# Moving the lower-expert result additions ahead of the last slot pair on the Pool and Vector engines, with a new split of the chunks

A Trainium2 kernel in raw Bass, reviewed for correctness before it was run.

## The reference

~~~python
import numpy as np
import jax
import jax.numpy as jnp
def _softmax(x, axis=-1):
    return jax.nn.softmax(x, axis=axis)
def _gelu(x):
    return jax.nn.gelu(x, approximate=True)
def _silu(x):
    return jax.nn.silu(x)
def _sigmoid(x):
    return jax.nn.sigmoid(x)
def _layernorm(x, axis=-1, eps=1e-05):
    m = jnp.mean(x, axis=axis, keepdims=True)
    v = jnp.var(x, axis=axis, keepdims=True)
    return (x - m) / jnp.sqrt(v + eps)
def _scatter_add(tgt, idx, src, axis=0):
    return tgt.at[idx].add(src)
def _segment_sum(src, seg, n):
    return jax.ops.segment_sum(src, seg, n)
kernel_name = 'mk_seq_preln_d1_jaxref_r8_be46c2'
def setup_inputs(seed: int=0):
    np.random.seed(seed)
    _w = jnp.asarray
    def _L0_attn_setup():
        import jax, jax.numpy as jnp
        import numpy as np
        B, L, D = (8, 256, 128)
        LN_EPS = 1e-05
        WKV_EPS = 1e-08
        def _ln(x, g, b):
            m = x.mean(-1, keepdims=True)
            v = x.var(-1, keepdims=True)
            return (x - m) * jax.lax.rsqrt(v + LN_EPS) * g + b
        def _shift(x):
            return jnp.pad(x, ((0, 0), (1, 0), (0, 0)))[:, :-1]
        def _wkv(k, v, time_decay, time_first):
            ew = jnp.exp(-jnp.exp(time_decay))
            e0 = jnp.exp(time_first + k[:, 0])
            a0 = e0 * v[:, 0]
            b0 = e0
            def step(carry, kv):
                a, b = carry
                kt, vt = kv
                ek = jnp.exp(kt)
                a = ew * a + ek * vt
                b = ew * b + ek
                return ((a, b), a / (b + WKV_EPS))
            xs = (jnp.swapaxes(k[:, 1:], 0, 1), jnp.swapaxes(v[:, 1:], 0, 1))
            _, outs = jax.lax.scan(step, (a0, b0), xs)
            out0 = (a0 / (b0 + WKV_EPS))[:, None]
            return jnp.concatenate([out0, jnp.swapaxes(outs, 0, 1)], axis=1)
        key = jax.random.key(seed)
        ks = jax.random.split(key, 10)
        s = 1.0 / np.sqrt(D)
        def w(k, shape, scale):
            return jax.random.normal(k, shape, jnp.float32) * scale
        return {'x': jax.random.normal(ks[0], (B, L, D), jnp.float32), 'ln1_g': jnp.ones((D,), jnp.float32), 'ln1_b': jnp.zeros((D,), jnp.float32), 'Wk': w(ks[1], (D, D), s), 'Wv': w(ks[2], (D, D), s), 'Wr': w(ks[3], (D, D), s), 'Wo': w(ks[4], (D, D), s), 'time_decay': w(ks[5], (D,), 0.1), 'time_first': w(ks[6], (D,), 0.1), 'mix_k': jnp.full((D,), 0.5, jnp.float32), 'mix_v': jnp.full((D,), 0.5, jnp.float32), 'mix_r': jnp.full((D,), 0.5, jnp.float32), 'ln2_g': jnp.ones((D,), jnp.float32), 'ln2_b': jnp.zeros((D,), jnp.float32), 'Wfk': w(ks[7], (D, 4 * D), s), 'Wfv': w(ks[8], (4 * D, D), 1.0 / np.sqrt(4 * D)), 'Wfr': w(ks[9], (D, D), s)}
    _L0_attn_in = _L0_attn_setup()
    def _L0_ffn_setup():
        import jax, jax.numpy as jnp
        import numpy as np
        TOP_K = 2
        key = jax.random.key(seed)
        k1, k2, k3, k4 = jax.random.split(key, 4)
        B, T, D, H, E = (2, 256, 128, 256, 8)
        x = jax.random.normal(k1, (B, T, D), dtype=jnp.float32)
        w12 = jax.random.normal(k2, (E, 2 * H, D), dtype=jnp.float32) * D ** (-0.5)
        w3 = jax.random.normal(k3, (E, D, H), dtype=jnp.float32) * H ** (-0.5)
        gate_w = jax.random.normal(k4, (E, D), dtype=jnp.float32) * D ** (-0.5)
        return {'x': x, 'w12': w12, 'w3': w3, 'gate_w': gate_w}
    _L0_ffn_in = _L0_ffn_setup()
    _d = {'L0_attn_x': _L0_attn_in['x'], 'L0_attn_ln1_g': _L0_attn_in['ln1_g'], 'L0_attn_ln1_b': _L0_attn_in['ln1_b'], 'L0_attn_Wk': _L0_attn_in['Wk'], 'L0_attn_Wv': _L0_attn_in['Wv'], 'L0_attn_Wr': _L0_attn_in['Wr'], 'L0_attn_Wo': _L0_attn_in['Wo'], 'L0_attn_time_decay': _L0_attn_in['time_decay'], 'L0_attn_time_first': _L0_attn_in['time_first'], 'L0_attn_mix_k': _L0_attn_in['mix_k'], 'L0_attn_mix_v': _L0_attn_in['mix_v'], 'L0_attn_mix_r': _L0_attn_in['mix_r'], 'L0_attn_ln2_g': _L0_attn_in['ln2_g'], 'L0_attn_ln2_b': _L0_attn_in['ln2_b'], 'L0_attn_Wfk': _L0_attn_in['Wfk'], 'L0_attn_Wfv': _L0_attn_in['Wfv'], 'L0_attn_Wfr': _L0_attn_in['Wfr'], 'L0_ffn_w12': _L0_ffn_in['w12'], 'L0_ffn_w3': _L0_ffn_in['w3'], 'L0_ffn_gate_w': _L0_ffn_in['gate_w']}
    _x0 = _d['L0_attn_x']
    _d['L0_attn_x'] = jax.random.normal(jax.random.fold_in(jax.random.key(seed), 1), (16, 256, 128), dtype=_x0.dtype)
    del _x0
    return _d
def reference(L0_attn_x, L0_attn_ln1_g, L0_attn_ln1_b, L0_attn_Wk, L0_attn_Wv, L0_attn_Wr, L0_attn_Wo, L0_attn_time_decay, L0_attn_time_first, L0_attn_mix_k, L0_attn_mix_v, L0_attn_mix_r, L0_attn_ln2_g, L0_attn_ln2_b, L0_attn_Wfk, L0_attn_Wfv, L0_attn_Wfr, L0_ffn_w12, L0_ffn_w3, L0_ffn_gate_w):
    def _L0_attn_ref(x, ln1_g, ln1_b, Wk, Wv, Wr, Wo, time_decay, time_first, mix_k, mix_v, mix_r, ln2_g, ln2_b, Wfk, Wfv, Wfr):
        import jax, jax.numpy as jnp
        import numpy as np
        B, L, D = (8, 256, 128)
        LN_EPS = 1e-05
        WKV_EPS = 1e-08
        def _ln(x, g, b):
            m = x.mean(-1, keepdims=True)
            v = x.var(-1, keepdims=True)
            return (x - m) * jax.lax.rsqrt(v + LN_EPS) * g + b
        def _shift(x):
            return jnp.pad(x, ((0, 0), (1, 0), (0, 0)))[:, :-1]
        def _wkv(k, v, time_decay, time_first):
            ew = jnp.exp(-jnp.exp(time_decay))
            e0 = jnp.exp(time_first + k[:, 0])
            a0 = e0 * v[:, 0]
            b0 = e0
            def step(carry, kv):
                a, b = carry
                kt, vt = kv
                ek = jnp.exp(kt)
                a = ew * a + ek * vt
                b = ew * b + ek
                return ((a, b), a / (b + WKV_EPS))
            xs = (jnp.swapaxes(k[:, 1:], 0, 1), jnp.swapaxes(v[:, 1:], 0, 1))
            _, outs = jax.lax.scan(step, (a0, b0), xs)
            out0 = (a0 / (b0 + WKV_EPS))[:, None]
            return jnp.concatenate([out0, jnp.swapaxes(outs, 0, 1)], axis=1)
        xn = _ln(x, ln1_g, ln1_b)
        xp = _shift(xn)
        k = (xn * mix_k + xp * (1.0 - mix_k)) @ Wk
        v = (xn * mix_v + xp * (1.0 - mix_v)) @ Wv
        r = jax.nn.sigmoid((xn * mix_r + xp * (1.0 - mix_r)) @ Wr)
        wkv = _wkv(k, v, time_decay, time_first)
        x = x + r * wkv @ Wo
        yn = _ln(x, ln2_g, ln2_b)
        yp = _shift(yn)
        kk = jnp.square(jax.nn.relu((0.5 * yn + 0.5 * yp) @ Wfk))
        rr = jax.nn.sigmoid(yn @ Wfr)
        return x + rr * (kk @ Wfv)
    def _L0_ffn_ref(x, w12, w3, gate_w):
        import jax, jax.numpy as jnp
        import numpy as np
        TOP_K = 2
        E = gate_w.shape[0]
        H = w3.shape[-1]
        scores = jnp.einsum('btd,ed->bte', x, gate_w)
        topk_scores, topk_idx = jax.lax.top_k(scores, TOP_K)
        topk_probs = jax.nn.softmax(topk_scores, axis=-1)
        total_probs = jnp.sum(jax.nn.one_hot(topk_idx, E, dtype=topk_probs.dtype) * topk_probs[..., None], axis=-2)
        h12 = jnp.einsum('btd,ehd->bteh', x, w12)
        h1, h2 = (h12[..., :H], h12[..., H:])
        hidden = jax.nn.silu(h1) * h2
        expert_out = jnp.einsum('bteh,edh->bted', hidden, w3)
        y = jnp.sum(total_probs[..., None] * expert_out, axis=-2)
        return y
    x = L0_attn_x
    x = x + _L0_attn_ref(_layernorm(x, axis=-1), L0_attn_ln1_g, L0_attn_ln1_b, L0_attn_Wk, L0_attn_Wv, L0_attn_Wr, L0_attn_Wo, L0_attn_time_decay, L0_attn_time_first, L0_attn_mix_k, L0_attn_mix_v, L0_attn_mix_r, L0_attn_ln2_g, L0_attn_ln2_b, L0_attn_Wfk, L0_attn_Wfv, L0_attn_Wfr)
    x = x + _L0_ffn_ref(_layernorm(x, axis=-1), L0_ffn_w12, L0_ffn_w3, L0_ffn_gate_w)
    return x
_drawn_inputs = setup_inputs
def setup_inputs(seed=0):
    import zlib
    import numpy as np
    out = dict(_drawn_inputs(seed))
    spreads = {'L0_attn_ln1_g': (1.0, 0.2),
     'L0_attn_ln1_b': (0.0, 0.1),
     'L0_attn_mix_k': (0.5, 0.6),
     'L0_attn_mix_v': (0.5, 0.2),
     'L0_attn_mix_r': (0.5, 0.6),
     'L0_attn_ln2_g': (1.0, 0.2),
     'L0_attn_ln2_b': (0.0, 0.1)}
    factors = {'L0_attn_time_decay': 2.895, 'L0_attn_time_first': 200.0}
    for name, (base, spread) in spreads.items():
        noise = np.random.default_rng([zlib.crc32(name.encode()), seed]).standard_normal(out[name].shape)
        drawn = base * np.exp(spread * noise) if base else spread * noise
        out[name] = jnp.asarray(drawn.astype(out[name].dtype))
    for name, factor in factors.items():
        out[name] = (out[name] * factor).astype(out[name].dtype)
    return out
~~~

## The kernel before

This version passed the check below.

Parts that the change does not touch are left out, as marked.

~~~python
import concourse.bass as bass
from concourse import mybir
from concourse.alu_op_type import AluOpType as ALU
from contextlib import ExitStack
F32 = mybir.dt.float32
BF16 = mybir.dt.bfloat16
I32 = mybir.dt.int32
U32 = mybir.dt.uint32
ACT = mybir.ActivationFunctionType
B, L, D = 16, 256, 128
P = 128
TOKENS = B * L
TILES = TOKENS // P
TPC = 4
CT = TPC * P
BPC = CT // L
CHUNKS = TILES // TPC
FFN = 4 * D
FB = FFN // P
E, H = 8, 256
LN_EPS = 1e-5
WKV_EPS = 1e-8
VEC = {n: i for i, n in enumerate(
    ["ln1_g", "ln1_b", "mix_k", "mix_v", "mix_r", "ln2_g", "ln2_b", "time_decay", "time_first"])}
WOFF = {}
# ... lines 26 to 29 left out
WCOLS = _at
TOPK = 2
ROW = D + 2
REGION = TOKENS + P
EW = 2 * H + 2 * D
SLOTS = TOKENS * TOPK // P + E
IDLE = E
RESULTS = TOKENS * TOPK
PAIRS = SLOTS // 2
BUFS = 6
NOWHERE = 2 * RESULTS
def build(nc, x_in, w_in, v_in, experts_in, out):
    ctx = ExitStack()
    with ctx:
        def sb(name, shape, dt=F32):
            return ctx.enter_context(nc.sbuf_tensor(name, shape, dt))
        def bank(name):
            return ctx.enter_context(nc.psum_tensor(name, [P, CT], F32))
        def sem(name):
            return ctx.enter_context(nc.semaphore(name))
# ... lines 50 to 87 left out
        ntile_i = sb("ntile_i", [P, E], I32); ntile = sb("ntile", [P, E]); cum = sb("cum", [P, E])
        ones_e = sb("ones_e", [P, E]); slot_no = sb("slot_no", [P, SLOTS])
        past = sb("past", [P, SLOTS, E]); past_tiles = sb("past_tiles", [P, SLOTS, E])
        slot_e = sb("slot_e", [P, SLOTS]); slot_first = sb("slot_first", [P, SLOTS])
        slot_row = sb("slot_row", [P, SLOTS], I32); slot_w = sb("slot_w", [P, SLOTS], I32)
        pair_slot = sb("pair_slot", [P, BUFS, PAIRS // BUFS]); used = sb("used", [P, TOPK, BUFS, PAIRS // BUFS])
        rounds_used = sb("rounds_used", [P, TOPK, BUFS]); last_scatter = sb("last_scatter", [P, TOPK, BUFS], I32)
        w_exp = sb("w_exp", [P, E * EW])
# ... lines 96 to 103 left out
        rows_d = nc.dram_tensor("rows_d", [E * REGION + IDLE * P, ROW], F32, kind="Internal").ap()
        res_d = nc.dram_tensor("res_d", [RESULTS, D], F32, kind="Internal").ap()
        p_up = [ctx.enter_context(nc.psum_tensor(f"p_up{n}", [P, 2, CT], F32)) for n in range(2)]
# ... lines 107 to 112 left out
        rr_done trr_ready fk_done relu_done kk_ready fv_done ffn_ready x3_ready mix_rest_ready w_mixed
        ln3_stats x3_kept ln3_moments ln3_var ln3_rstd xm_ready xm_T xmT_ready scores_done stored
        pads consts scores_in picking both_ready gap_ready egap_ready
        esum_ready prob1 prob2 chunk_seen_ready seen_ready rank_done spot_ready spots_ready pos_ready rows_copied
        labelled order_known
        dispatched idle_filled pad_filled total_done total_int table_steps table_w table_row table_used
        z1_wait_taken y1_wait_taken experts_in
        xg_T xgT_ready up_done tanh_ready gate_h_ready hid_ready down_done
        yo_ready""".split() + [f"o_in{k}_{c}" for k in range(TOPK) for c in range(CHUNKS)]\
            + ["lower_added", "lower_added_pool", "higher_added"]
        names += [f"{n}{b}" for n in ("xg_loaded", "scattered") for b in range(BUFS)]
        S = {n: sem(n) for n in names}
        def W(n):
            a, b = WOFF[n]
            return w_sb[:, a:b]
        def V(n):
            return vec[:, VEC[n]:VEC[n] + 1]
        def is_last(c):
            return isinstance(c, int) and c == CHUNKS - 1
        def after_dispatched(eng, c):
            if not is_last(c):
                after(eng, "dispatched", 16 * TPC * TOPK * c)
        def after(eng, name, count):
            if isinstance(count, int) and count <= 0:
                return
            eng.wait_ge(S[name], count)
        def upto(count):
            return min(count, CHUNKS) if isinstance(count, int) else count
        LN1_GROUPS = [(0, 1), (1, 2), (2, 5), (5, CHUNKS)]
        def after_ln1(eng, c):
            group = [n for n, (first, last) in enumerate(LN1_GROUPS) if not isinstance(c, int) or first <= c < last][-1]
            eng.wait_ge(S["nm1_ready"], group + 1)
        def tiles(c):
            return slice(c * TPC, (c + 1) * TPC)
        def tiles_of(c):
            return bass.ds(c * TPC, TPC)
        block = ctx.enter_context(nc.Block())
        def pipeline(eng, steps):
            lags = [lag for _, lag in steps]
            first, last = min(lags), CHUNKS - 1 + max(lags)
            lo, hi = max(lags) + 1, CHUNKS - 1 + min(lags)
            def turn(i):
                for step, lag in steps:
                    if not isinstance(i, int) or 0 <= i - lag < CHUNKS:
                        step(i - lag)
            for i in range(first, lo):
                turn(i)
            with eng.Fori(lo, hi + 1) as i:
                turn(i)
            for i in range(hi + 1, last + 1):
                turn(i)
        def rounds(eng, steps, first_round):
            lags = [lag for _, lag in steps]
            last_round = (PAIRS - 1 + min(lags) - (BUFS - 1)) // BUFS
            def turn(r, u):
                for step, lag in steps:
                    if not isinstance(r, int) or 0 <= r * BUFS + u - lag < PAIRS:
                        off, place = divmod(u - lag, BUFS)
                        step(r * BUFS + (u - lag), r + off, place)
            for i in range(min(lags), first_round * BUFS):
                turn(i // BUFS, i % BUFS)
            with eng.Fori(first_round, last_round + 1) as r:
                for u in range(BUFS):
                    turn(r, u)
            for i in range((last_round + 1) * BUFS, PAIRS + max(lags)):
                turn(i // BUFS, i % BUFS)
        def fill_pads(eng, experts):
            for e in experts:
                n = eng.value_load(total_i[0:1, e:e + 1], min_val=0, max_val=TOKENS)
                eng.dma_start(rows_d[bass.ds(n + e * REGION, P), :], pad[:, :]).then_inc(S["pad_filled"], 16)
        DVE_CHUNKS = 5
        def add_result(eng, k, c, done):
            eng.wait_ge(S[f"o_in{k}_{c}"], 16)
            eng.tensor_tensor(x_all[:, tiles(c), :], x_all[:, tiles(c), :], o_all[:, k, tiles(c), :],
                              ALU.add).then_inc(S[done], 1)
        @block.sync
        def _(sp):
            sp.dma_start(x_all[:, 0:TPC, :], x_in[:, 0:TPC, :]).then_inc(S["x_first"], 16)
            sp.dma_start(x_all[:, TPC:2 * TPC, :], x_in[:, TPC:2 * TPC, :]).then_inc(S["x_second"], 16)
            sp.dma_start(x_all[:, 2 * TPC:, :], x_in[:, 2 * TPC:, :]).then_inc(S["x_rest"], 16)
            def keep(c):
                after(sp, "x3_ready", c + 1)
                sp.dma_start(x_all[:, tiles_of(c), :], x3[:, :, :]).then_inc(S["x3_kept"], 16)
            pipeline(sp, [(keep, 0)])
            sp.wait_ge(S["total_int"], 1)
            sp.wait_ge(S["pads"], 3)
            fill_pads(sp, range(0, E, 2))
            def first_rows(q):
                return [nc.values_load(slot_row[0:1, bass.ds(q * 2 + n, 1)], engines=(mybir.EngineType.SP,),
                                       min_val=0, max_val=E * REGION + (IDLE - 1) * P) for n in range(2)]
            sp.wait_ge(S["table_row"], 1)
            early = [first_rows(q) for q in range(2)]
            sp.wait_ge(S["pad_filled"], 16 * E)
            sp.wait_ge(S["idle_filled"], 16)
            sp.wait_ge(S["dispatched"], 16 * TILES * TOPK)
            def load(q, r, u):
                first_row = early[q] if isinstance(q, int) and q < len(early) else first_rows(q)
                after(sp, "yo_ready", q - BUFS + 1)
                for n in range(2):
                    sp.dma_start(xg[u][:, n, :], rows_d[bass.ds(first_row[n], P), :]).then_inc(S[f"xg_loaded{u}"], 16)
            rounds(sp, [(load, 0)], 1)
            sp.wait_ge(S["table_used"], 1)
            for k in range(TOPK):
                written = [nc.values_load(last_scatter[0:1, k, u:u + 1], engines=(mybir.EngineType.SP,), min_val=32,
                                          max_val=32 * PAIRS // BUFS) for u in range(BUFS)]
                for u in range(BUFS):
                    sp.wait_ge(S[f"scattered{u}"], written[u])
                res_v = res_d[k * TOKENS:(k + 1) * TOKENS, :].rearrange("(p t) d -> p t d", p=P)
                for c in range(CHUNKS):
                    sp.dma_start(o_all[:, k, tiles(c), :], res_v[:, tiles(c), :]).then_inc(S[f"o_in{k}_{c}"], 16)
        @block.gpsimd
        def _(pool):
            pool.memset(ident[:, :], 0.0).then_inc(S["zeroed"], 1)
            pool.memset(neg_half[:, :, :], -0.5).then_inc(S["halves"], 1)
            pool.memset(xn[:, :, 0:1], 0.0)
            pool.memset(yn[:, :, 0:1], 0.0)
            pool.memset(decay[:, :], 0.0).then_inc(S["zeroed"], 1)
            pool.wait_ge(S["zeroed"], 2)
            pool.affine_select(out=ident[:, :], in_=ident[:, :], compare_op=ALU.not_equal, fill=1.0, base=0,
                               pattern=[[-1, P]], channel_multiplier=1).then_inc(S["ident_ready"], 1)
            pool.memset(ones[:, :], 1.0).then_inc(S["consts"], 1)
            pool.memset(tri[:, :], 1.0).then_inc(S["consts"], 1)
            pool.memset(pad[:, :], 0.0).then_inc(S["pads"], 1)
            pool.wait_ge(S["pads"], 1)
            pool.memset(pad[:, D:D + 1].bitcast(I32), NOWHERE).then_inc(S["pads"], 1)
            pool.memset(ones_e[:, :], 1.0).then_inc(S["consts"], 1)
            pool.wait_ge(S["consts"], 2)
            pool.affine_select(out=tri[:, :], in_=tri[:, :], compare_op=ALU.is_gt, fill=0.0, base=0,
                               pattern=[[1, P]], channel_multiplier=-1).then_inc(S["consts"], 1)
            small = dict(channel_multiplier=0, allow_small_or_imprecise_dtypes=True)
            pool.iota(rev[:, :, :], pattern=[[0, TPC], [-1, E]], base=E, **small).then_inc(S["consts"], 1)
            pool.iota(region[:, :, :], pattern=[[0, TPC], [REGION, E]], base=0, **small).then_inc(S["consts"], 1)
            pool.iota(slot_no[:, :], pattern=[[1, SLOTS]], base=0, **small).then_inc(S["consts"], 1)
            pool.iota(pair_slot[:, :, :], pattern=[[2, BUFS], [2 * BUFS, PAIRS // BUFS]], base=0, **small)\
                .then_inc(S["consts"], 1)
            pool.iota(token_no[:, :], pattern=[[1, TILES]], base=0, channel_multiplier=TILES,
# ... lines 249 to 252 left out
            def ln1_power(n):
                first, last = LN1_GROUPS[n]
                part = slice(first * TPC, last * TPC)
                pool.wait_ge(S["ln1_var"], last)
                pool.tensor_tensor(rs1[:, :, part], var1[:, :, part], neg_half[:, :, part], ALU.pow).then_inc(S["ln1_rstd"], 1)
                pool.wait_ge(S["ln1_rstd"], n + 1)
                pool.tensor_tensor(nm1[:, :, part], rs1[:, :, part],
                                   neg1[:, part].rearrange("p (o t) -> p o t", o=1).to_broadcast([P, 2, (last - first) * TPC]),
                                   ALU.mult).then_inc(S["nm1_ready"], 1)
            for n in range(len(LN1_GROUPS) - 1):
                ln1_power(n)
            def last_ln1_power(c):
                if isinstance(c, int) and c == 0:
                    ln1_power(len(LN1_GROUPS) - 1)
            def ln2_power(c):
                after(pool, "ln2_var", c + 1)
                after(pool, "z2_ready", c)
                pool.tensor_tensor(rs2[:, :], var2[:, :], neg_half[:, 0, 0:TPC], ALU.pow).then_inc(S["ln2_rstd"], 1)
                after(pool, "ln2_rstd", c + 1)
                pool.tensor_tensor(nm2[:, :], rs2[:, :], neg2[:, :], ALU.mult).then_inc(S["nm2_ready"], 1)
            def add_residual(c):
                after(pool, "x2_ready", c + 1)
                pool.tensor_tensor(x_all[:, tiles_of(c), :], x_all[:, tiles_of(c), :], x2[:, :, :], ALU.add)\
                    .then_inc(S["res_ready"], 1)
            def gate_sums(c):
                after(pool, "gate_r1", c + 1)
                after(pool, "num_ready", c + 1)
                after(pool, "rw_ready", c)
                pool.tensor_tensor(gated[:, :], tr[:, :], num[:, :], ALU.mult).then_inc(S["gated_ready"], 1)
            def add_ffn(c):
                after(pool, "ffn_ready", c + 1)
                after(pool, "res_ready", c + 1)
                after(pool, "x3_kept", 16 * c)
                after(pool, "xm_ready", c)
                pool.tensor_tensor(x3[:, :, :], ffn[:, :].rearrange("p (t d) -> p t d", t=TPC),
                                   x_all[:, tiles_of(c), :], ALU.add).then_inc(S["x3_ready"], 1)
            def shift_sum(c):
                after(pool, "yn_ready", c + 1)
                after(pool, "fk_done", FB * c)
                pool.tensor_tensor(ysum[:, :, :], yn[:, :, 1:L + 1], yn[:, :, 0:L], ALU.add)\
                    .then_inc(S["ysum_ready"], 1)
            def ln3_power(c):
                after(pool, "ln3_var", c + 1)
                after(pool, "xm_ready", c)
                pool.tensor_tensor(rs3[:, :], var3[:, :], neg_half[:, 0, 0:TPC], ALU.pow).then_inc(S["ln3_rstd"], 1)
            def dispatch(c, tiles):
                if 0 in tiles:
                    after(pool, "rows_copied", c + 1)
                    after(pool, "labelled", c + 1)
                    after(pool, "prob2", c + 1)
                    after(pool, "pos_ready", c + 1)
                for t in tiles:
                    for k in range(TOPK):
                        row = pos_of[is_last(c)][:, k, t:t + 1]
                        pool.indirect_dma_start(
                            out=rows_d[:, :], out_offset=bass.IndirectOffsetOnAxis(ap=row, axis=0),
                            in_=rows_of[is_last(c)][:, t, k, :], in_offset=None, bounds_check=c + E * REGION, oob_is_err=False)\
                            .then_inc(S["dispatched"], 16)
            def dispatch_first(c):
                dispatch(c, [0, 1])
            def dispatch_second(c):
                dispatch(c, [2, 3])
            pipeline(pool, [(add_ffn, 3), (shift_sum, 2), (add_residual, 2), (ln3_power, 3), (last_ln1_power, 2),
                            (dispatch_first, 4), (ln2_power, 1), (dispatch_second, 4), (gate_sums, 0)])
            def scatter(q, r, u):
                after(pool, "yo_ready", q + 1)
                for n in range(2):
                    row = result_row[u][:, n:n + 1]
                    pool.indirect_dma_start(
                        out=res_d[:, :], out_offset=bass.IndirectOffsetOnAxis(ap=row, axis=0),
                        in_=yo[u][:, n, :], in_offset=None, bounds_check=q + RESULTS, oob_is_err=False)\
                        .then_inc(S[f"scattered{u}"], 16)
            rounds(pool, [(scatter, 0)], 0)
            pool.wait_ge(S["x3_kept"], 16 * CHUNKS)
            for c in range(DVE_CHUNKS, CHUNKS):
                add_result(pool, 0, c, "lower_added_pool")
            for u in range(BUFS):
                pool.wait_ge(S[f"scattered{u}"], 32 * PAIRS // BUFS)
        @block.scalar
        def _(act):
            act.dma_start(vec[:, :], v_in).then_inc(S["vecs_in"], 16)
            act.dma_start(w_sb[:, :], w_in).then_inc(S["weights_in"], 16)
            act.dma_start(w_exp[:, :], experts_in).then_inc(S["experts_in"], 16)
            act.wait_ge(S["pads"], 3)
            act.dma_start(rows_d[E * REGION:, :].rearrange("(k p) w -> p k w", p=P),
                          pad[:, :].rearrange("p (o w) -> p o w", o=1).to_broadcast([P, IDLE, ROW])).then_inc(S["idle_filled"], 16)
            act.wait_ge(S["vecs_in"], 16)
            act.activation(ew[:, 0:1], V("time_decay"), ACT.Exp).then_inc(S["ew_ready"], 1)
            act.wait_ge(S["ew_ready"], 1)
            act.activation(ew[:, 1:2], ew[:, 0:1], ACT.Exp, scale=-1.0).then_inc(S["ew2_ready"], 1)
            act.wait_ge(S["zeroed"], 2)
            act.wait_ge(S["ew2_ready"], 1)
            dv = decay[:, :].rearrange("p (b l) -> p b l", b=BPC)
            act.activation(dv[:, :, 1:L], dv[:, :, 1:L], ACT.Identity, bias=ew[:, 1:2]).then_inc(S["decay_ready"], 1)
            mix = vec[:, VEC["mix_k"]:VEC["mix_k"] + 3]
            act.activation(rest_mix[:, :], mix, ACT.Copy, scale=-1.0, bias=1.0).then_inc(S["mix_rest_ready"], 1)
            act.wait_ge(S["mix_rest_ready"], 1)
            act.wait_ge(S["weights_in"], 16)
            for n, w in enumerate(["Wk", "Wv", "Wr"]):
                act.activation(w_mix[:, n, 0, :], W(w), ACT.Copy, scale=mix[:, n:n + 1])
                act.activation(w_mix[:, n, 1, :], W(w), ACT.Copy, scale=rest_mix[:, n:n + 1]).then_inc(S["w_mixed"], 1)
            act.activation(wfv_half[:, :], W("Wfv"), ACT.Copy, scale=0.5).then_inc(S["w_mixed"], 1)
            def normed_x(c):
                after(act, "z1_T", c + 1)
                after(act, "r_done", c)
                act.activation(xn[:, :, 1:L + 1], p_tr[:, :].rearrange("p (b l) -> p b l", b=BPC), ACT.Identity,
                               bias=V("ln1_b"), scale=V("ln1_g")).then_inc(S["xn_ready"], 1)
            def first_apply(c):
                after_ln1(act, c)
                after(act, "z1_T", c)
                after(act, "z1_wait_taken", c)
                act.activation(z1_wait[:, :], V("mix_k"), ACT.Copy).then_inc(S["z1_wait_taken"], 1)
                for t in range(TPC):
                    xt = x_all[:, bass.ds(c * TPC + t, 1), :].rearrange("p o d -> p (o d)")
                    last = act.activation(z1[:, t, :], xt, ACT.Identity, scale=rs1[:, 1, bass.ds(c * TPC + t, 1)],
                                          bias=nm1[:, 1, bass.ds(c * TPC + t, 1)])
                last.then_inc(S["z1_ready"], 1)
            def first_norm(c):
                after_ln1(act, c)
                after(act, "x2_ready", c)
                after(act, "y1_wait_taken", c)
                act.activation(y1_wait[:, :], V("mix_k"), ACT.Copy).then_inc(S["y1_wait_taken"], 1)
                for t in range(TPC):
                    xt = x_all[:, bass.ds(c * TPC + t, 1), :].rearrange("p o d -> p (o d)")
                    last = act.activation(y1[:, t, :], xt, ACT.Identity, scale=rs1[:, 0, bass.ds(c * TPC + t, 1)],
                                          bias=nm1[:, 0, bass.ds(c * TPC + t, 1)])
                last.then_inc(S["y1_ready"], 1)
            def second_apply(c):
                after(act, "nm2_ready", c + 1)
                after(act, "z2_T", c)
                for t in range(TPC):
                    last = act.activation(z2[:, t, :], x2[:, t, :], ACT.Identity, scale=rs2[:, t:t + 1],
                                          bias=nm2[:, t:t + 1])
                last.then_inc(S["z2_ready"], 1)
            def exps(c):
                after(act, "k_done", c + 1)
                after(act, "den_ready", c)
                pk = p_k[:, :].rearrange("p (b l) -> p b l", b=BPC)
                act.activation(ek[:, :, 0:1], pk[:, :, 0:1], ACT.Exp, bias=V("time_first"))
                act.activation(ek[:, :, 1:L], pk[:, :, 1:L], ACT.Exp).then_inc(S["exp_done"], 1)
# ... lines 393 to 408 left out
            def relu(f):
                def step(c):
                    after(act, "fv_done", FB * (c - 1) + f + 1)
                    after(act, "fk_done", FB * c + f + 1)
                    act.activation(hr[:, f, :], p_h[f % 2][:, :], ACT.Relu, scale=0.5).then_inc(S["relu_done"], 1)
                return step
            def square(f):
                def step(c):
                    after(act, "relu_done", FB * c + f + 1)
                    act.activation(kk[:, f, :], hr[:, f, :], ACT.Square).then_inc(S["kk_ready"], 1)
                return step
            def normed_m(c):
                after(act, "xm_T", c + 1)
# ... lines 422 to 455 left out
            rounds(act, [(turned_rows, -1), (tanh, 0), (expert_weights, -2)], 1)
            for c in range(CHUNKS):
                act.wait_ge(S["higher_added"], c + 1)
                act.dma_start(out[:, tiles(c), :], x_all[:, tiles(c), :]).then_inc(S["stored"], 16)
            act.wait_ge(S["stored"], 16 * CHUNKS)
        @block.tensor
        def _(pe):
# ... lines 463 to 474 left out
            def turn_x(c):
                after(pe, "z1_ready", c + 1)
                after(pe, "xmT_ready", c - 3)
                if isinstance(c, int):
                    after(pe, "yn_ready", c - 2)
                    after(pe, "xn_ready", c)
                turn_tiles(z1, "z1_T")
            def project(n, p_out, done, guards):
                def step(c):
# ... lines 484 to 488 left out
                    pe.matmul(o, w_mix[:, n, 1, :], xn[:, :, 0:L], start=False, stop=True).then_inc(S[done], 1)
                return step
            k_in = project(0, p_k, "k_done", lambda c: [("exp_done", c)])
            v_in = project(1, p_v, "v_done", lambda c: [("ekv_ready", c)])
# ... lines 493 to 500 left out
            def turn_y(c):
                after(pe, "z2_ready", c + 1)
                after(pe, "xn_ready", upto(c + 3))
                if isinstance(c, int):
                    after(pe, "xmT_ready", c - 1)
                turn_tiles(z2, "z2_T")
# ... lines 507 to 513 left out
            def ffn_in(f):
                def step(c):
                    after(pe, "ysum_ready", c + 1)
                    after(pe, "relu_done", FB * c + f - 1)
                    pe.matmul(p_h[f % 2][:, :], W("Wfk")[:, f * P:(f + 1) * P],
                              ysum[:, :, :].rearrange("p b l -> p (b l)"), start=True, stop=True)\
                        .then_inc(S["fk_done"], 1)
                return step
            def ffn_out(f):
                def step(c):
# ... lines 524 to 526 left out
                    for t in range(TPC):
                        mm = pe.matmul(p_f[:, t * P:(t + 1) * P], kk[:, f, t * P:(t + 1) * P],
                                       wfv_half[:, f * P:(f + 1) * P],
                                       start=(f == 0 and t == 0), stop=(f == FB - 1 and t == TPC - 1))
                    mm.then_inc(S["fv_done"], 1)
                return step
            def turn_m(c):
                if is_last(c):
                    after(pe, "trr_ready", CHUNKS)
                    warm_up(3, p_tok)
                after(pe, "xm_ready", c + 1)
                after(pe, "yn_ready", upto(c + 2))
                if isinstance(c, int):
                    after(pe, "xmT_ready", c)
                turn_tiles(xm, "xm_T")
            def scores(c):
                after(pe, "xmT_ready", c + 1)
                after(pe, "gate_r", upto(c + 4))
                if isinstance(c, int):
                    after(pe, "spot_ready", c)
                for t in range(TPC):
# ... lines 548 to 560 left out
            pipeline(pe, [(gate_in, 3), (r_in, 1), (ffn_in(0), 3), (attn_out, 2), (ffn_in(1), 3), (ffn_in(2), 3),
                          (turn_m, 4), (ffn_out(0), 3), (turn_x, 0), (scores, 4), (ffn_in(3), 3), (ffn_out(1), 3),
                          (ffn_out(2), 3), (ffn_out(3), 3), (k_in, 0), (turn_y, 2), (ranks, 4), (v_in, 0)])
            pe.wait_ge(S["seen_ready"], CHUNKS + 1)
            pe.wait_ge(S["spot_ready"], CHUNKS)
            pe.matmul(p_r[:, 0:E], ones[:, :], seen[:, :], start=True, stop=True).then_inc(S["total_done"], 1)
            pe.wait_ge(S["table_w"], 1)
# ... lines 568 to 597 left out
        def _(dve):
            dve.memset(seen[:, :], 0.0).then_inc(S["seen_ready"], 1)
            def moments(src, st, mv, which, c):
# ... lines 601 to 603 left out
                after(dve, which + "_stats", c + 1)
                w = int(which[2]) - 1
                dve.tensor_copy(moments_wait[:, w:w + 1], st[:, TPC - 1, 0:1])
                for t in range(TPC):
# ... lines 608 to 610 left out
            def ln1(c):
                if isinstance(c, int) and c < 2:
                    dve.wait_ge(S["x_first" if c == 0 else "x_second"], 16)
                else:
# ... lines 615 to 629 left out
            def last_ln1(c):
                if isinstance(c, int) and c == 0:
                    ln1_group(len(LN1_GROUPS) - 1)
            dve.wait_ge(S["decay_ready"], 1)
# ... lines 634 to 684 left out
            def flat(ap, o):
                return ap.rearrange("p (t o) -> p t o", o=1).to_broadcast([P, TPC, E])
            PICKS = 10
            def picked(c, ins, n):
# ... lines 689 to 721 left out
                after_dispatched(dve, c)
                with nc.allow_low_precision(reason="whole numbers under 2**24, summed in float32"):
                    dve.tensor_reduce(pos_of[is_last(c)][:, :, :], spots[:, :, :, :], mybir.AxisListType.X, ALU.add)\
                        .then_inc(S["pos_ready"], 1)
            def label(c):
                after(dve, "egap_ready", c + 1)
                dve.tensor_scalar(esum[:, :], egap[:, :], 1.0, None, ALU.add).then_inc(S["esum_ready"], 1)
                dve.tensor_tensor(higher[:, 0, :], low[:, 0, :], low[:, 1, :], ALU.is_lt)
                dve.tensor_tensor(higher[:, 1, :], low[:, 1, :], low[:, 0, :], ALU.is_lt).then_inc(S["order_known"], 1)
                after(dve, "order_known", c + 1)
                after_dispatched(dve, c)
                rows = rows_of[is_last(c)]
                for k in range(TOPK):
                    last = dve.scalar_tensor_tensor(out=rows[:, :, k, D].bitcast(I32), in0=higher[:, k, :],
                                                    scalar=float(TOKENS), in1=token_no[:, tiles_of(c)],
                                                    op0=ALU.mult, op1=ALU.add)
                last.then_inc(S["labelled"], 1)
                after(dve, "esum_ready", c + 1)
                dve.reciprocal(prob[:, :, 0], esum[:, :]).then_inc(S["prob1"], 1)
                after(dve, "prob1", c + 1)
                dve.tensor_copy(rows[:, :, 0, D + 1], prob[:, :, 0])
                dve.tensor_tensor(rows[:, :, 1, D + 1], prob[:, :, 0], egap[:, :], ALU.mult).then_inc(S["prob2"], 1)
            pipeline(dve, [(place, 4), (ln3, 3), (last_ln1, 2), (label, 4), (wkv_sums, 0), (ln3_apply, 3), (ln2, 1),
                           (invert, 0), (pick, 3), (gated_ffn, 2), (receptance, 0)])
            steps_made = [0]
            def link(ins):
                steps_made[0] += 1
                ins.then_inc(S["table_steps"], 1)
                dve.wait_ge(S["table_steps"], steps_made[0])
            dve.wait_ge(S["total_done"], 1)
            link(dve.tensor_copy(total[:, :], p_r[:, 0:E]))
            dve.tensor_copy(total_i[:, :], total[:, :]).then_inc(S["total_int"], 1)
            link(dve.tensor_scalar(ntile_i[:, :], total[:, :], float(P - 1), None, ALU.add))
            link(dve.tensor_scalar(ntile_i[:, :], ntile_i[:, :], P.bit_length() - 1, None, ALU.arith_shift_right))
            link(dve.tensor_copy(ntile[:, :], ntile_i[:, :]))
            link(dve.tensor_tensor_scan(cum[:, :], ones_e[:, :], ntile[:, :], 0.0, ALU.mult, ALU.add))
            over_e = lambda ap: ap.rearrange("p (s o) -> p s o", o=1).to_broadcast([P, SLOTS, E])
            over_s = lambda ap: ap.rearrange("p (o e) -> p o e", o=1).to_broadcast([P, SLOTS, E])
            link(dve.tensor_tensor(past[:, :, :], over_e(slot_no[:, :]), over_s(cum[:, :]), ALU.is_ge))
            link(dve.tensor_reduce(slot_e[:, :], past[:, :, :], mybir.AxisListType.X, ALU.add))
            dve.tensor_scalar(slot_w[:, :], slot_e[:, :], float(E - 1), float(EW), ALU.min, ALU.mult)\
                .then_inc(S["table_w"], 1)
            link(dve.tensor_tensor(past_tiles[:, :, :], past[:, :, :], over_s(ntile[:, :]), ALU.mult))
            link(dve.tensor_reduce(slot_first[:, :], past_tiles[:, :, :], mybir.AxisListType.X, ALU.add))
            link(dve.tensor_tensor(slot_first[:, :], slot_no[:, :], slot_first[:, :], ALU.subtract))
            link(dve.tensor_scalar(slot_first[:, :], slot_first[:, :], float(P), None, ALU.mult))
            dve.scalar_tensor_tensor(out=slot_row[:, :], in0=slot_e[:, :], scalar=float(REGION), in1=slot_first[:, :],
                                     op0=ALU.mult, op1=ALU.add).then_inc(S["table_row"], 1)
            for k in range(TOPK):
                tiles_until = cum[:, E - TOPK + k:E - TOPK + k + 1]
                last = dve.tensor_scalar(used[:, k, :, :], pair_slot[:, :, :], tiles_until, None, ALU.is_lt)
            link(last)
            link(dve.tensor_reduce(rounds_used[:, :, :], used[:, :, :, :], mybir.AxisListType.X, ALU.add))
            dve.tensor_scalar(last_scatter[:, :, :], rounds_used[:, :, :], 1.0, 32.0, ALU.max, ALU.mult)\
                .then_inc(S["table_used"], 1)
            def gate_hidden(q, _, u):
                after(dve, "tanh_ready", q + 1)
                after(dve, "hid_ready", q)
                dve.scalar_tensor_tensor(out=gate_h[:, :, :], in0=th[:, :, :], scalar=1.0, in1=p_up[u % 2][:, :, 0:H],
                                         op0=ALU.add, op1=ALU.mult).then_inc(S["gate_h_ready"], 1)
                after(dve, "gate_h_ready", q + 1)
                after(dve, "down_done", q - 1)
                dve.tensor_tensor(hid[u % 2][:, :, :, :].rearrange("p n j m -> p n (j m)"), gate_h[:, :, :],
                                  p_up[u % 2][:, :, H:2 * H], ALU.mult).then_inc(S["hid_ready"], 1)
            def weigh(q, r, u):
                after(dve, "down_done", q + 1)
                after(dve, f"scattered{u}", r * 32)
                dve.tensor_copy(result_row[u][:, :].rearrange("p (n o) -> p n o", o=1),
                                xg[u][:, :, D:D + 1].bitcast(U32))
                for n in range(2):
                    last = dve.tensor_scalar(yo[u][:, n, :], (p_r, p_f)[u % 2][:, n * D:(n + 1) * D],
                                             xg[u][:, n, D + 1:D + 2], 0.5, ALU.mult, ALU.mult)
                last.then_inc(S["yo_ready"], 1)
            rounds(dve, [(gate_hidden, 0), (weigh, 1)], 2)
            dve.wait_ge(S["x3_kept"], 16 * CHUNKS)
            for c in range(DVE_CHUNKS):
                add_result(dve, 0, c, "lower_added")
            for c in range(CHUNKS):
                if c < DVE_CHUNKS:
                    dve.wait_ge(S["lower_added"], c + 1)
                else:
                    dve.wait_ge(S["lower_added_pool"], c - DVE_CHUNKS + 1)
                add_result(dve, 1, c, "higher_added")
def kernel(**inputs):
    import numpy as np
    import concourse.bacc as bacc
    from concourse.bass_utils import run_bass_kernel_spmd as run
    a = {k.replace("L0_attn_", "").replace("L0_ffn_", ""): np.asarray(v) for k, v in inputs.items()}
    arrays = {
        "x": a["x"].reshape(TILES, P, D).transpose(1, 0, 2),
        "weights": np.concatenate([a["Wk"], a["Wv"], a["Wr"], a["Wo"], a["Wfr"], a["Wfk"],
                                   a["Wfv"].reshape(FB, P, D).transpose(1, 0, 2).reshape(P, FFN),
                                   a["gate_w"].T], axis=1),
        "vecs": np.stack([a[n] for n in VEC], axis=1),
        "experts": np.concatenate([a["w12"].transpose(2, 0, 1),
                                   a["w3"].transpose(2, 0, 1).reshape(2, P, E, D).transpose(1, 2, 0, 3).reshape(P, E, 2 * D)],
                                  axis=2).reshape(P, E * EW),
    }
    arrays = {k: np.ascontiguousarray(v) for k, v in arrays.items()}
    nc = bacc.Bacc("TRN2", target_bir_lowering=False, num_devices=1)
    args = [nc.dram_tensor(k, v.shape, F32, kind="ExternalInput").ap() for k, v in arrays.items()]
    args.append(nc.dram_tensor("out", [P, TILES, D], F32, kind="ExternalOutput").ap())
    build(nc, *args)
    r = run(nc, [arrays], core_ids=[0])
    return r.results[0]["out"].transpose(1, 0, 2).reshape(B, L, D)
~~~

## The change

The additions of each token's lower-expert result into `x_all` are moved from after the expert rounds to just before the last slot pair, so they overlap with the remaining expert work. An assertion records why this is allowed: lower results come only from experts 0 to 6, whose tiles never reach the last two slots. The Vector engine now takes three chunks before its last `weigh`, and Pool takes five before its last `scatter`. The higher-expert additions stay at the end and wait chunk by chunk on the lower ones.

~~~diff
--- before.py
+++ after.py
@@ -179,9 +179,12 @@
         def fill_pads(eng, experts):
             for e in experts:
                 n = eng.value_load(total_i[0:1, e:e + 1], min_val=0, max_val=TOKENS)
                 eng.dma_start(rows_d[bass.ds(n + e * REGION, P), :], pad[:, :]).then_inc(S["pad_filled"], 16)
-        DVE_CHUNKS = 5
+        DVE_CHUNKS = 3
+        def is_last_pair(q):
+            assert (RESULTS - (E - 1)) // P + E - 1 <= SLOTS - 2
+            return isinstance(q, int) and q == PAIRS - 1
         def add_result(eng, k, c, done):
             eng.wait_ge(S[f"o_in{k}_{c}"], 16)
             eng.tensor_tensor(x_all[:, tiles(c), :], x_all[:, tiles(c), :], o_all[:, k, tiles(c), :],
                               ALU.add).then_inc(S[done], 1)
@@ -313,20 +316,23 @@
             def dispatch_second(c):
                 dispatch(c, [2, 3])
             pipeline(pool, [(add_ffn, 3), (shift_sum, 2), (add_residual, 2), (ln3_power, 3), (last_ln1_power, 2),
                             (dispatch_first, 4), (ln2_power, 1), (dispatch_second, 4), (gate_sums, 0)])
+            def add_lower():
+                pool.wait_ge(S["x3_kept"], 16 * CHUNKS)
+                for c in range(DVE_CHUNKS, CHUNKS):
+                    add_result(pool, 0, c, "lower_added_pool")
             def scatter(q, r, u):
+                if is_last_pair(q):
+                    add_lower()
                 after(pool, "yo_ready", q + 1)
                 for n in range(2):
                     row = result_row[u][:, n:n + 1]
                     pool.indirect_dma_start(
                         out=res_d[:, :], out_offset=bass.IndirectOffsetOnAxis(ap=row, axis=0),
                         in_=yo[u][:, n, :], in_offset=None, bounds_check=q + RESULTS, oob_is_err=False)\
                         .then_inc(S[f"scattered{u}"], 16)
             rounds(pool, [(scatter, 0)], 0)
-            pool.wait_ge(S["x3_kept"], 16 * CHUNKS)
-            for c in range(DVE_CHUNKS, CHUNKS):
-                add_result(pool, 0, c, "lower_added_pool")
             for u in range(BUFS):
                 pool.wait_ge(S[f"scattered{u}"], 32 * PAIRS // BUFS)
         @block.scalar
         def _(act):
@@ -782,9 +788,15 @@
                 after(dve, "gate_h_ready", q + 1)
                 after(dve, "down_done", q - 1)
                 dve.tensor_tensor(hid[u % 2][:, :, :, :].rearrange("p n j m -> p n (j m)"), gate_h[:, :, :],
                                   p_up[u % 2][:, :, H:2 * H], ALU.mult).then_inc(S["hid_ready"], 1)
+            def add_lower():
+                dve.wait_ge(S["x3_kept"], 16 * CHUNKS)
+                for c in range(DVE_CHUNKS):
+                    add_result(dve, 0, c, "lower_added")
             def weigh(q, r, u):
+                if is_last_pair(q):
+                    add_lower()
                 after(dve, "down_done", q + 1)
                 after(dve, f"scattered{u}", r * 32)
                 dve.tensor_copy(result_row[u][:, :].rearrange("p (n o) -> p n o", o=1),
                                 xg[u][:, :, D:D + 1].bitcast(U32))
@@ -792,11 +804,8 @@
                     last = dve.tensor_scalar(yo[u][:, n, :], (p_r, p_f)[u % 2][:, n * D:(n + 1) * D],
                                              xg[u][:, n, D + 1:D + 2], 0.5, ALU.mult, ALU.mult)
                 last.then_inc(S["yo_ready"], 1)
             rounds(dve, [(gate_hidden, 0), (weigh, 1)], 2)
-            dve.wait_ge(S["x3_kept"], 16 * CHUNKS)
-            for c in range(DVE_CHUNKS):
-                add_result(dve, 0, c, "lower_added")
             for c in range(CHUNKS):
                 if c < DVE_CHUNKS:
                     dve.wait_ge(S["lower_added"], c + 1)
                 else:
~~~

## The check

The check is the build for the chip, then a run in the instruction-level simulator with its race detector on. The run must end, and the outputs must be finite and agree with the reference within bounds. The ways it can end:

A. it passes
B. a data race: two accesses to the same memory (SBUF, PSUM or DRAM) that nothing orders, a PSUM bank conflict among them
C. a semaphore race: a wait that different increments can meet, or an increment or clear that is not ordered with a wait and can change what the wait sees
D. deadlock or hang: instructions wait on each other for ever, whether the build finds the cycle, the simulator stops, or the run times out
E. NaN or inf turns up in an output or on the way
F. wrong values: finite, but they differ from the reference by more than the check allows
G. a read of memory that was never written or still holds another tile's data, or an access out of bounds
H. the build refuses the kernel: no space, an operand or instruction that the hardware rules do not allow, or a check of the builder such as low-precision accumulation
I. the chip stops the program with an error

## The review, before the run

**Constants.** `TOKENS` is 4096, `RESULTS` is 8192, `SLOTS` is 64 + 8 = 72, `PAIRS` is 36, `BUFS` is 6 and `CHUNKS` is 8. The last pair is q = 35.

**Is the early addition legal?** The assertion gives 8185 // 128 + 7 = 63 + 7 = 70 <= 70, so it holds. Experts 0 to 6 fill at most 70 tiles. `used[:, 0]` marks a pair when 2q < `cum[E-2]`, so q is at most 34. For u = 5 the SP wait is therefore at most 5 × 32 = 160, which pairs 5, 11, 17, 23 and 29 supply. The clamp to at least one round is met by pairs 0 to 5. Loading `o_all[:, 0]` never needs pair 35, so there is no cycle through SP.

**Vector placement.** `rounds(dve, [(gate_hidden, 0), (weigh, 1)], 2)` has `last_round` = (35 + 0 − 5) // 6 = 5. The `Fori` covers turns 12 to 35, and in it `weigh` reaches q = 34. The tail is `range(36, 37)`. It calls `weigh(35, 5, 5)` with a Python int, so `is_last_pair` is true and `add_lower` is emitted once. By then `weigh(34)` and `gate_hidden(35)` have been issued, so Pool can scatter pair 34 and SP can load. `lower_added` gets 3 increments, and the waits `c + 1` for c = 0 to 2 are met.

**Pool placement, the least trusted place.** `rounds(pool, [(scatter, 0)], 0)` has only lag 0. `last_round` is again 5, the prologue `range(0, 0)` is empty, and `Fori(0, 6)` covers q = 0 to 35. The tail is `range((5 + 1) * 6, 36 + 0)` = `range(36, 36)`, also empty.

Every `scatter` is therefore traced inside the `Fori`, where `q = r * BUFS + u` is a symbolic loop value. `is_last_pair` returns `isinstance(q, int) and q == PAIRS - 1`, which is false for all six traced bodies. The branch `if is_last_pair(q): add_lower()` never emits anything on Pool. Vector has an int last pair only because its lag of 1 pushes `weigh(35)` past the loop.

**Count of `lower_added_pool`.** Its only increments are in Pool's `add_lower`, and the old unconditional loop after `rounds` was removed. The total is 0, where 5 are needed.

In the final loop, c = 3 takes the `else` branch. It runs `dve.wait_ge(S["lower_added_pool"], c - DVE_CHUNKS + 1)`, which waits for 1. Vector stops there for ever. `higher_added` stops at 3, so ACT blocks on `act.wait_ge(S["higher_added"], c + 1)` at c = 3. Pool passes its final `scattered{u}` waits (6 × 32 = 192 each) and finishes. SP also finishes. No remaining instruction can release Vector.

**Other checks, found safe.**
- `x_all`: both `add_lower` bodies wait for `x3_kept` at 128 before touching it. Chunks are disjoint, and the higher additions wait for the lower ones.
- `o_all`: each (k, chunk) slice has its own `o_in{k}_{c}` semaphore with a full wait of 16. The Trainium skill's page on DMA says that only the full count shows all the data has landed.
- `res_d`: the register-valued waits before SP's reads are unchanged. Rows for k = 0 come only from pairs up to 34, and the later scatter of pair 35 writes rows for k = 1 or skipped rows.
- `yo`, `result_row` and `p_r`/`p_f`: their guards in `weigh` still follow `add_lower`. Delaying `weigh(35)` overwrites nothing, because no later pair exists.
- Build: shapes, dtypes and operators of the additions are the same as before.

No value reaches a comparison, because the last five chunks are never stored.

Chances: A 3%, B 2%, C 1%, D 91%, E 0%, F 1%, G 1%, H 1%, I 0%.

Forecast: D

## The result

The version deadlocked.

~~~text
DeadlockException: Deadlock detected!
simulate(): machine quiescent with 5 timeline(s) still parked — deadlock:
  core 0 I-2335: parked on SemWait { wait: SyncWait { sync_type: semaphore, id: 222, ant_name: Some("higher_added"), wait_mode: sem_ge_imm, wait_value: Some(4), wait_reg: None }, receive_overhead_ns: 4 }
  core 0 I-4990: parked on SemWait { wait: SyncWait { sync_type: semaphore, id: 221, ant_name: Some("lower_added_pool"), wait_mode: sem_ge_imm, wait_value: Some(1), wait_reg: None }, receive_overhead_ns: 11 }
  core 0 I-5012: parked on SemWait { wait: SyncWait { sync_type: semaphore, id: 97, ant_name: Some("barrier_Pool_Activation_PE_DVE_SP_release"), wait_mode: sem_ge_imm, wait_value: Some(1), wait_reg: None }, receive_overhead_ns: 12 }
  core 0 I-5016: parked on SemWait { wait: SyncWait { sync_type: semaphore, id: 97, ant_name: Some("barrier_Pool_Activation_PE_DVE_SP_release"), wait_mode: sem_ge_imm, wait_value: Some(1), wait_reg: None }, receive_overhead_ns: 0 }
  core 0 I-5018: parked on SemWait { wait: SyncWait { sync_type: semaphore, id: 96, ant_name: Some("barrier_Pool_Activation_PE_DVE_SP_gather"), wait_mode: sem_ge_imm, wait_value: Some(4), wait_reg: None }, receive_overhead_ns: 8 }
  The program has branches, so an instruction said to be still to come may never run.
  Core 0: DVE is stuck at I-4990 (EventSemaphore, just before kernel.py:189): lower_added_pool (Sem221) is 0 and must be >= 1. Nothing found on this core adds to it.
  Core 0: SP is stuck at I-5016 (EventSemaphore, just after kernel.py:225): barrier_Pool_Activation_PE_DVE_SP_release (Sem97) is 0 and must be >= 1. PL I-5019 (EventSemaphore) would add 4, but comes 1 instruction after I-5018, where PL is stuck.
  Core 0: PL is stuck at I-5018 (EventSemaphore): barrier_Pool_Activation_PE_DVE_SP_gather (Sem96) is 2 and must be >= 4. ACT I-5009 (Drain, just after kernel.py:465) would add 1, but comes 6 instructions after I-2335, where ACT is stuck; 1 more instruction would add to it.
  Core 0: PE is stuck at I-5012 (EventSemaphore, just after kernel.py:598): barrier_Pool_Activation_PE_DVE_SP_release (Sem97) is 0 and must be >= 1. PL I-5019 (EventSemaphore) would add 4, but comes 1 instruction after I-5018, where PL is stuck.
  Core 0: ACT is stuck at I-2335 (DMACopy, kernel.py:465): higher_added (Sem222) is 3 and must be >= 4. DVE I-4991 (TensorTensor, kernel.py:189) would add 1, but comes 1 instruction after I-4990, where DVE is stuck; 4 more instructions would add to it.
~~~

## The repair

A later version passed the same check. Against the failing version:

~~~diff
--- before.py
+++ after.py
@@ -155,21 +155,21 @@
                 for step, lag in steps:
                     if not isinstance(i, int) or 0 <= i - lag < CHUNKS:
                         step(i - lag)
             for i in range(first, lo):
                 turn(i)
             with eng.Fori(lo, hi + 1) as i:
                 turn(i)
             for i in range(hi + 1, last + 1):
                 turn(i)
-        def rounds(eng, steps, first_round):
+        def rounds(eng, steps, first_round, peeled_rounds=0):
             lags = [lag for _, lag in steps]
-            last_round = (PAIRS - 1 + min(lags) - (BUFS - 1)) // BUFS
+            last_round = (PAIRS - 1 + min(lags) - (BUFS - 1)) // BUFS - peeled_rounds
             def turn(r, u):
                 for step, lag in steps:
                     if not isinstance(r, int) or 0 <= r * BUFS + u - lag < PAIRS:
                         off, place = divmod(u - lag, BUFS)
                         step(r * BUFS + (u - lag), r + off, place)
             for i in range(min(lags), first_round * BUFS):
                 turn(i // BUFS, i % BUFS)
             with eng.Fori(first_round, last_round + 1) as r:
                 for u in range(BUFS):
@@ -325,19 +325,19 @@
                 if is_last_pair(q):
                     add_lower()
                 after(pool, "yo_ready", q + 1)
                 for n in range(2):
                     row = result_row[u][:, n:n + 1]
                     pool.indirect_dma_start(
                         out=res_d[:, :], out_offset=bass.IndirectOffsetOnAxis(ap=row, axis=0),
                         in_=yo[u][:, n, :], in_offset=None, bounds_check=q + RESULTS, oob_is_err=False)\
                         .then_inc(S[f"scattered{u}"], 16)
-            rounds(pool, [(scatter, 0)], 0)
+            rounds(pool, [(scatter, 0)], 0, peeled_rounds=1)
             for u in range(BUFS):
                 pool.wait_ge(S[f"scattered{u}"], 32 * PAIRS // BUFS)
         @block.scalar
         def _(act):
             act.dma_start(vec[:, :], v_in).then_inc(S["vecs_in"], 16)
             act.dma_start(w_sb[:, :], w_in).then_inc(S["weights_in"], 16)
             act.dma_start(w_exp[:, :], experts_in).then_inc(S["experts_in"], 16)
             act.wait_ge(S["pads"], 3)
             act.dma_start(rows_d[E * REGION:, :].rearrange("(k p) w -> p k w", p=P),
~~~

## Which parts matter

Each of these was run through the same check:

- only the part of the repair at lines 164 to 166 (from `def rounds(eng, steps, first_round):`) of the failing version: deadlocked, as before

## Why

**The fault.** Pool's five lower additions are never emitted. The change deleted the unconditional loop after `rounds` on Pool and moved it into `add_lower`. That function is called only under `if is_last_pair(q):`, and the helper returns `isinstance(q, int) and q == PAIRS - 1`. The test is made while the program is built, so it can be true only where `q` is a Python number.

**Why `q` is never a number on Pool.** The call is `rounds(pool, [(scatter, 0)], 0)`.
- `last_round` is (36 − 1 + 0 − 5) // 6 = 5.
- The prologue is `range(0, 0)`.
- The loop is `Fori(0, 6)`, which covers q = 0 to 35.
- The tail is `range(36, 36)`.

Both the prologue and the tail are empty. Every traced `scatter` gets `q` built from the loop register, `isinstance` is false six times, and nothing is emitted. Pair 35 still runs, but as the sixth slot of the loop's last trip.

**Why Vector is right with the same helper.** Its steps have lags 0 and 1 and `last_round` is also 5, but its tail is `range(36, 37)`. There `weigh` gets the number 35, so `lower_added` receives its three increments.

**How the message comes about.** In code order, Pool's only increments of `lower_added_pool` would stand before its closing `scattered{u}` waits. Pool is already past those waits. It is parked at the closing barrier, on the gather semaphore.

Vector's final loop handles c = 0 to 2 through `lower_added` and raises `higher_added` to 3. At c = 3 it takes `dve.wait_ge(S["lower_added_pool"], c - DVE_CHUNKS + 1)`, a wait for 1 on a semaphore that stands at 0. The tool says "Nothing found on this core adds to it."

ACT, in its output loop, stands before the store of c = 3. It waits for `higher_added` 4 and sees 3. The increment it needs belongs to the `add_result` right behind Vector's wait. PE, SP and Pool have reached the closing barrier, which Vector and ACT never join. This is not a cycle: Pool's five increments are missing and everything else waits behind the first of them.

**The repair.** `rounds` gains `peeled_rounds`, which is subtracted from `last_round`, and Pool's call passes `peeled_rounds=1`. Pool's loop becomes `Fori(0, 5)` for q = 0 to 29, and the tail becomes `range(30, 36)`. There `scatter` gets numbers, and at q = 35 `add_lower` is emitted once. Its chunks 3 to 7 give five increments, which meet Vector's waits for 1 to 5.

This cures the fault: the missing additions are now executed. It does not relax any wait.

The part run settles which line acts. The new parameter in `rounds` alone, with its default 0, leaves `last_round` as it was, and that version deadlocked as before. The argument at Pool's call changes the behaviour. It needs the parameter in order to be accepted; the call alone was not run. `DVE_CHUNKS`, the assertion and Vector's `add_lower` are untouched by the repair and have no part in the fault.

**Not settled.** Keeping the additions unconditionally after `rounds` on Pool should also end the hang, at the price of the overlap (not run). No run shows what the new placement gains in time.

## On a chip

The chip would hang too, because the instruction stream holds no increment of `lower_added_pool` and Vector's wait can never be met. This rests on the code, on the tool's line that nothing on the core adds to it, and on the Trainium skill's page "Debugging Trainium Hangs", which gives unsatisfiable semaphore waits as a cause of hangs.

## The review in hindsight

The forecast and the cause were both right. The deciding step was working out `rounds` for each engine separately: "the prologue `range(0, 0)` is empty, and `Fori(0, 6)` covers q = 0 to 35", with the tail "`range(36, 36)`, also empty". It then compared this with Vector, whose lag of 1 leaves `weigh(35)` in the tail with a Python number. A reading that tested the helper on Vector alone would have found it sound.

The review then counted the semaphore, 0 increments against 5 needed, and named the first unmet wait, c = 3. It also predicted that `higher_added` stops at 3 and that ACT blocks there. The tool shows `lower_added_pool` at 0 and `higher_added` at 3, with Vector and ACT parked where the review said. No real flaw shows, except that Pool and SP "finish" only as far as the closing barrier.

## What to carry to other kernels

When work is hung on a build-time test such as `isinstance(q, int) and q == last`, work out the prologue, loop and tail ranges for every engine that uses it. If the loop swallows the last trip and `q` is built from the loop register, the branch emits nothing and the build does not complain. When an unconditional producer moves under a condition, count its emitted increments again against every wait. The same helper can be right on one engine and empty on another when their lags differ.
